# A change to a kernel

A Trainium2 kernel in Tile. Each change is traced through the code before it is run; then its result is given, and at the end why.

## The reference

~~~python
import numpy as np
import jax
import jax.numpy as jnp
def _softmax(x, axis=-1):
    return jax.nn.softmax(x, axis=axis)
def _gelu(x):
    return jax.nn.gelu(x, approximate=True)
def _silu(x):
    return jax.nn.silu(x)
def _sigmoid(x):
    return jax.nn.sigmoid(x)
def _layernorm(x, axis=-1, eps=1e-5):
    m = jnp.mean(x, axis=axis, keepdims=True)
    v = jnp.var(x, axis=axis, keepdims=True)
    return (x - m) / jnp.sqrt(v + eps)
def _scatter_add(tgt, idx, src, axis=0):
    return tgt.at[idx].add(src)
def _segment_sum(src, seg, n):
    return jax.ops.segment_sum(src, seg, n)
kernel_name = 'mk_rec_standalone_d1_rec_0c4865'
def setup_inputs(seed: int = 0):
    np.random.seed(seed)
    _w = jnp.asarray
    def _rec_inputs():
        import jax
        import jax.numpy as jnp
        _rk = jax.random.key(seed)
        r_inputs = -0.000292821 + 1.00034 * jax.random.normal(jax.random.fold_in(_rk, 1), (4096, 32, 64), jnp.float32)
        return r_inputs
    r_inputs = _rec_inputs()
    def _L0_rec_setup():
        import jax, jax.numpy as jnp
        import numpy as np
        F = 32
        def _pair_indices(f):
            i_idx, j_idx = np.triu_indices(f, k=1)
            return (jnp.asarray(i_idx), jnp.asarray(j_idx))
        key = jax.random.key(seed)
        k1, k2 = jax.random.split(key)
        B, D = (2048, 64)
        P = F * (F - 1) // 2
        inputs = jax.random.normal(k1, (B, F, D), dtype=jnp.float32)
        W = jax.random.normal(k2, (P, D, D), dtype=jnp.float32) * (1.0 / np.sqrt(D))
        return {'inputs': inputs, 'W': W}
    _L0_rec_all = _L0_rec_setup()
    _L0_rec_in = {k: v for k, v in _L0_rec_all.items() if k in ('W', )}
    del _L0_rec_all
    return {
        "r_inputs": r_inputs,
        "L0_rec_W": _L0_rec_in["W"],
    }
def reference(r_inputs, L0_rec_W):
    import jax
    import jax.numpy as jnp
    def _L0_rec_ref(inputs, W):
        import jax, jax.numpy as jnp
        import numpy as np
        F = 32
        def _pair_indices(f):
            i_idx, j_idx = np.triu_indices(f, k=1)
            return (jnp.asarray(i_idx), jnp.asarray(j_idx))
        i_idx, j_idx = _pair_indices(F)
        vi = inputs[:, i_idx, :]
        vj = inputs[:, j_idx, :]
        vdotw = jnp.einsum('bpd,pde->bpe', vi, W)
        inter = vdotw * vj
        B = inputs.shape[0]
        return inter.reshape(B, -1)
    y = _L0_rec_ref(r_inputs, L0_rec_W)
    return y
~~~

## The kernel

This version passes the check below.

~~~python
from contextlib import ExitStack
import concourse.bass as bass
import concourse.tile as tile
from concourse import mybir
from concourse.bass import ts
from concourse.masks import make_identity
from concourse._compat import with_exitstack
F32 = mybir.dt.float32
F32R = mybir.dt.float32r
ALU = mybir.AluOpType
P = 128
NPS = 1024
BANK = 512
IG = 4
STORE = 2048
AHEAD = 2
STAGES = 3
@with_exitstack
def pair_bilinear_kernel(
    ctx: ExitStack,
    tc: tile.TileContext,
    x: bass.AP,
    w: bass.AP,
    out: bass.AP,
    F: int,
    D: int,
):
    nc = tc.nc
    B = x.shape[0]
    NT = B // P
    NG = F // IG
    width = [(F - 1 - i) * D for i in range(F)]
    off = [sum(width[:i]) for i in range(F + 1)]
    stores = []
    for i in range(F - 1):
        if stores and off[i + 1] - off[stores[-1][0]] <= STORE:
            stores[-1].append(i)
        else:
            stores.append([i])
    store_of = {i: s for s in stores for i in s}
    const = ctx.enter_context(tc.tile_pool(name="const", bufs=1))
    xpool = ctx.enter_context(tc.tile_pool(name="x", bufs=2))
    ppool = ctx.enter_context(tc.tile_pool(name="parts", bufs=2))
    spool = ctx.enter_context(tc.tile_pool(name="stat", bufs=3))
    opool = ctx.enter_context(tc.tile_pool(name="o", bufs=5))
    ps_t = ctx.enter_context(tc.tile_pool(name="ps_t", bufs=2, space=bass.MemoryType.PSUM))
    ps_m = ctx.enter_context(tc.tile_pool(name="ps_m", bufs=3, space=bass.MemoryType.PSUM))
    ident = const.tile([P, P], F32, tag="ident", name="ident")
    make_identity(nc, ident)
    wm = const.tile([P, off[F - 1]], F32R, tag="wm", name="wm")
    def load_x(t):
        xt = xpool.tile([P, F * D], F32, tag="x", name=f"x_{t}")
        nc.sync.dma_start(out=xt, in_=x[ts(t, P), :])
        return xt
    def stationary(t, g, xt):
        xg = xt[:, ts(g, IG * D)].rearrange("p (i d) -> p i d", d=D)
        parts = ppool.tile([P, IG, 3, D], F32R, tag="parts", name=f"parts_{t}_{g}")
        nc.scalar.copy(parts[:, :, 0, :], xg)
        nc.scalar.copy(parts[:, :, 2, :], parts[:, :, 0, :])
        nc.gpsimd.tensor_tensor(parts[:, :, 1, :], xg, parts[:, :, 0, :], ALU.subtract)
        flat = parts.bitcast(F32).rearrange("p i c d -> p i (c d)")
        st = spool.tile([P, 2, IG, P], F32R, tag="st", name=f"st_{t}_{g}")
        for s in range(2):
            pt = ps_t.tile([P, IG, P], F32, tag="pt", name=f"pt_{t}_{g}_{s}")
            for k in range(IG):
                nc.tensor.transpose(pt[:, k, :], flat[:, k, s * D : s * D + P], ident)
            nc.scalar.copy(st[:, s, :, :], pt)
        return st
    def load_w(q):
        sg = opool.tile([P, STORE], F32, tag="o", name=f"w_{q}")
        for h in range(2):
            i = 2 * q + h
            if width[i]:
                nc.sync.dma_start(
                    out=sg[h * D : (h + 1) * D, : width[i]],
                    in_=w[:, off[i] : off[i] + width[i]],
                )
        return sg
    def split_w(q, sg):
        for h in range(2):
            i = 2 * q + h
            if not width[i]:
                continue
            here, there = slice(h * D, (h + 1) * D), slice((1 - h) * D, (2 - h) * D)
            cols = slice(off[i], off[i] + width[i])
            src = sg[here, : width[i]]
            nc.scalar.copy(wm[here, cols], src)
            eng = nc.vector if h else nc.gpsimd
            eng.tensor_tensor(wm[there, cols], src, wm[here, cols], ALU.subtract)
    steps = [(t, g) for t in range(NT) for g in range(NG)]
    xs = {0: load_x(0)}
    sts, sgs = {}, {}
    for q in range(STAGES):
        sgs[q] = load_w(q)
    for k in range(AHEAD):
        t, g = steps[k]
        sts[k] = stationary(t, g, xs[t])
    osb = None
    for k, (t, g) in enumerate(steps):
        if g == 0 and t + 1 < NT:
            xs[t + 1] = load_x(t + 1)
        if k + AHEAD < len(steps):
            t1, g1 = steps[k + AHEAD]
            sts[k + AHEAD] = stationary(t1, g1, xs[t1])
        xt, st = xs[t], sts.pop(k)
        for i in range(g * IG, min((g + 1) * IG, F - 1)):
            if t == 0 and i % 2 == 0:
                split_w(i // 2, sgs.pop(i // 2))
                if i // 2 + STAGES < F // 2:
                    sgs[i // 2 + STAGES] = load_w(i // 2 + STAGES)
            group = store_of[i]
            o0 = off[group[0]]
            if i == group[0]:
                osb = opool.tile([P, STORE], F32, tag="o", name=f"o_{t}_{i}")
            for c0 in range(0, width[i], NPS):
                n = min(NPS, width[i] - c0)
                pm = ps_m.tile([P, NPS], F32, tag="pm", name=f"pm_{t}_{i}_{c0}")
                for s in range(2):
                    for b0 in range(0, n, BANK):
                        b1 = min(b0 + BANK, n)
                        nc.tensor.matmul(
                            pm[:, b0:b1],
                            st[:, s, i % IG, :],
                            wm[:, off[i] + c0 + b0 : off[i] + c0 + b1],
                            start=s == 0,
                            stop=s == 1,
                        )
                o = off[i] - o0 + c0
                xj = (i + 1) * D + c0
                nc.vector.tensor_tensor(
                    osb[:, o : o + n], pm[:, :n], xt[:, xj : xj + n], ALU.mult
                )
            if i == group[-1]:
                o1 = off[i + 1]
                nc.sync.dma_start(out=out[ts(t, P), o0:o1], in_=osb[:, : o1 - o0])
def kernel(r_inputs, L0_rec_W):
    import numpy as np
    import concourse.bacc as bacc
    from concourse.bass_utils import run_bass_kernel_spmd
    B, F, D = r_inputs.shape
    NP = L0_rec_W.shape[0]
    x = np.ascontiguousarray(r_inputs).reshape(B, F * D)
    w = np.ascontiguousarray(np.transpose(L0_rec_W, (1, 0, 2))).reshape(D, NP * D)
    nc = bacc.Bacc("TRN2", target_bir_lowering=False, num_devices=1)
    x_d = nc.dram_tensor("in_x_dram", x.shape, F32, kind="ExternalInput").ap()
    w_d = nc.dram_tensor("in_w_dram", w.shape, F32, kind="ExternalInput").ap()
    o_d = nc.dram_tensor("out_0_dram", (B, NP * D), F32, kind="ExternalOutput").ap()
    with tile.TileContext(nc) as tc:
        pair_bilinear_kernel(tc, x_d, w_d, o_d, F, D)
    r = run_bass_kernel_spmd(nc, [{"in_x_dram": x, "in_w_dram": w}], core_ids=[0])
    return r.results[0]["out_0_dram"]
~~~

## The check

Each version is built for the chip and then run in the instruction-level simulator with its race detector on. The run must end, and the outputs must be finite and agree with the reference within bounds. A version can fail by a data race, a semaphore race, a deadlock, NaN or inf, wrong values, a read of memory that it has not written, or a refusal by the build. The simulator fills memory that was never written with NaN and refuses most reads of bytes that still belong to an earlier tile. Tile gives a tile its slot at its first write; tiles of one tag take their slots in the order in which the code first writes them, while other ready work may be reordered; a deadlock over slots is found when the kernel is built. The race detector takes semaphore waits and drains, with what follows from them, as order. Queue order serves between TensorE's matmuls and transposes, except in the row-tile case below; on another engine it does not order a compute instruction's write after an earlier compute instruction's read, whatever the distance. It also counts as data races, when nothing orders them, two engines on one PSUM bank and 32-partition quadrant, reads included; two matmuls from different row tiles of one tiling mode into one bank and quadrant; and two Pool instructions in which different Q7 cores both read or both write the same 16 partitions, the cores being counted from each operand's start partition. A wait on an engine's compute instruction covers its earlier compute instructions. Most reads of SBUF or PSUM bytes last written under another tensor's name are refused, padding included.

## Change 1, to the kernel above

~~~diff
--- before.py
+++ after.py
@@ -11,9 +11,12 @@
 P = 128
 NPS = 1024
 BANK = 512
+LO_POOL = ()
 IG = 4
-STORE = 2048
-AHEAD = 2
+STORE = 1984
+LO_AHEAD = 1
+FIRST = 2
+XAHEAD = 6
 STAGES = 3
 @with_exitstack
 def pair_bilinear_kernel(
@@ -39,12 +42,13 @@
             stores.append([i])
     store_of = {i: s for s in stores for i in s}
     const = ctx.enter_context(tc.tile_pool(name="const", bufs=1))
-    xpool = ctx.enter_context(tc.tile_pool(name="x", bufs=2))
+    xpool = ctx.enter_context(tc.tile_pool(name="x", bufs=3))
     ppool = ctx.enter_context(tc.tile_pool(name="parts", bufs=2))
     spool = ctx.enter_context(tc.tile_pool(name="stat", bufs=3))
     opool = ctx.enter_context(tc.tile_pool(name="o", bufs=5))
     ps_t = ctx.enter_context(tc.tile_pool(name="ps_t", bufs=2, space=bass.MemoryType.PSUM))
     ps_m = ctx.enter_context(tc.tile_pool(name="ps_m", bufs=3, space=bass.MemoryType.PSUM))
+    ctx.enter_context(tc.manual_schedule())
     ident = const.tile([P, P], F32, tag="ident", name="ident")
     make_identity(nc, ident)
     wm = const.tile([P, off[F - 1]], F32R, tag="wm", name="wm")
@@ -52,12 +56,14 @@
         xt = xpool.tile([P, F * D], F32, tag="x", name=f"x_{t}")
         nc.sync.dma_start(out=xt, in_=x[ts(t, P), :])
         return xt
-    def stationary(t, g, xt):
-        xg = xt[:, ts(g, IG * D)].rearrange("p (i d) -> p i d", d=D)
+    def split_x(t, g):
+        xg = xs[t][:, ts(g, IG * D)].rearrange("p (i d) -> p i d", d=D)
         parts = ppool.tile([P, IG, 3, D], F32R, tag="parts", name=f"parts_{t}_{g}")
         nc.scalar.copy(parts[:, :, 0, :], xg)
+        nc.gpsimd.tensor_tensor(parts[:, :, 1, :], xg, parts[:, :, 0, :], ALU.subtract)
         nc.scalar.copy(parts[:, :, 2, :], parts[:, :, 0, :])
-        nc.gpsimd.tensor_tensor(parts[:, :, 1, :], xg, parts[:, :, 0, :], ALU.subtract)
+        return parts
+    def transpose_x(t, g, parts):
         flat = parts.bitcast(F32).rearrange("p i c d -> p i (c d)")
         st = spool.tile([P, 2, IG, P], F32R, tag="st", name=f"st_{t}_{g}")
         for s in range(2):
@@ -76,63 +82,85 @@
                     in_=w[:, off[i] : off[i] + width[i]],
                 )
         return sg
-    def split_w(q, sg):
-        for h in range(2):
-            i = 2 * q + h
-            if not width[i]:
-                continue
-            here, there = slice(h * D, (h + 1) * D), slice((1 - h) * D, (2 - h) * D)
-            cols = slice(off[i], off[i] + width[i])
-            src = sg[here, : width[i]]
-            nc.scalar.copy(wm[here, cols], src)
-            eng = nc.vector if h else nc.gpsimd
-            eng.tensor_tensor(wm[there, cols], src, wm[here, cols], ALU.subtract)
-    steps = [(t, g) for t in range(NT) for g in range(NG)]
-    xs = {0: load_x(0)}
-    sts, sgs = {}, {}
-    for q in range(STAGES):
-        sgs[q] = load_w(q)
-    for k in range(AHEAD):
-        t, g = steps[k]
-        sts[k] = stationary(t, g, xs[t])
-    osb = None
-    for k, (t, g) in enumerate(steps):
-        if g == 0 and t + 1 < NT:
-            xs[t + 1] = load_x(t + 1)
-        if k + AHEAD < len(steps):
-            t1, g1 = steps[k + AHEAD]
-            sts[k + AHEAD] = stationary(t1, g1, xs[t1])
-        xt, st = xs[t], sts.pop(k)
-        for i in range(g * IG, min((g + 1) * IG, F - 1)):
-            if t == 0 and i % 2 == 0:
-                split_w(i // 2, sgs.pop(i // 2))
-                if i // 2 + STAGES < F // 2:
-                    sgs[i // 2 + STAGES] = load_w(i // 2 + STAGES)
-            group = store_of[i]
-            o0 = off[group[0]]
-            if i == group[0]:
-                osb = opool.tile([P, STORE], F32, tag="o", name=f"o_{t}_{i}")
-            for c0 in range(0, width[i], NPS):
-                n = min(NPS, width[i] - c0)
-                pm = ps_m.tile([P, NPS], F32, tag="pm", name=f"pm_{t}_{i}_{c0}")
-                for s in range(2):
-                    for b0 in range(0, n, BANK):
-                        b1 = min(b0 + BANK, n)
-                        nc.tensor.matmul(
-                            pm[:, b0:b1],
-                            st[:, s, i % IG, :],
-                            wm[:, off[i] + c0 + b0 : off[i] + c0 + b1],
-                            start=s == 0,
-                            stop=s == 1,
-                        )
-                o = off[i] - o0 + c0
-                xj = (i + 1) * D + c0
-                nc.vector.tensor_tensor(
-                    osb[:, o : o + n], pm[:, :n], xt[:, xj : xj + n], ALU.mult
-                )
-            if i == group[-1]:
-                o1 = off[i + 1]
-                nc.sync.dma_start(out=out[ts(t, P), o0:o1], in_=osb[:, : o1 - o0])
+    def split_w(i):
+        h = i % 2
+        here, there = slice(h * D, (h + 1) * D), slice((1 - h) * D, (2 - h) * D)
+        cols = slice(off[i], off[i] + width[i])
+        src = sgs[i // 2][here, : width[i]]
+        nc.scalar.copy(wm[here, cols], src)
+        eng = nc.gpsimd if i in LO_POOL else nc.vector
+        eng.tensor_tensor(wm[there, cols], src, wm[here, cols], ALU.subtract)
+    def products(t, i, st, osb, o0):
+        for c0 in range(0, width[i], NPS):
+            n = min(NPS, width[i] - c0)
+            pm = ps_m.tile([P, NPS], F32, tag="pm", name=f"pm_{t}_{i}_{c0}")
+            for s in range(2):
+                for b0 in range(0, n, BANK):
+                    b1 = min(b0 + BANK, n)
+                    nc.tensor.matmul(
+                        pm[:, b0:b1],
+                        st[:, s, i % IG, :],
+                        wm[:, off[i] + c0 + b0 : off[i] + c0 + b1],
+                        start=s == 0,
+                        stop=s == 1,
+                    )
+            o = off[i] - o0 + c0
+            xj = (i + 1) * D + c0
+            nc.vector.tensor_tensor(
+                osb[:, o : o + n], pm[:, :n], xs[t][:, xj : xj + n], ALU.mult
+            )
+    NI = F - 1
+    units = [(t, g) for g in range(NG) for t in range(FIRST)]
+    units += [(t, g) for t in range(FIRST, NT) for g in range(NG)]
+    work = []
+    for g in range(NG):
+        for i in range(g * IG, min((g + 1) * IG, NI)):
+            work += [(t, i, g * FIRST + t) for t in range(FIRST)]
+    for k in range(NG * FIRST, len(units)):
+        t, g = units[k]
+        work += [(t, i, k) for i in range(g * IG, min((g + 1) * IG, NI))]
+    xs, parts, sts, sgs, osb = {}, {}, {}, {}, {}
+    def need_x(k):
+        if k < len(units) and units[k][0] not in xs:
+            xs[units[k][0]] = load_x(units[k][0])
+    def need_parts(k):
+        if k < len(units) and k not in parts:
+            parts[k] = split_x(*units[k])
+    def need_st(k):
+        if k < len(units) and k not in sts:
+            sts[k] = transpose_x(*units[k], parts[k])
+    def need_w(q):
+        if q < F // 2 and q not in sgs:
+            sgs[q] = load_w(q)
+    need_x(0)
+    need_w(0)
+    need_x(FIRST - 1)
+    for q in range(1, STAGES):
+        need_w(q)
+    split = -1
+    need_parts(0)
+    need_st(0)
+    last = -1
+    for t, i, k in work:
+        if t < FIRST:
+            while split < min(i + LO_AHEAD, NI - 1):
+                split += 1
+                split_w(split)
+                if split % 2:
+                    need_w(split // 2 + STAGES)
+        if k > last:
+            last = k
+            need_x(k + XAHEAD)
+            need_parts(k + 1)
+            need_st(k + 1)
+            need_parts(k + 2)
+        group = store_of[i]
+        o0, o1 = off[group[0]], off[group[-1] + 1]
+        if i == group[0]:
+            osb[t] = opool.tile([P, STORE], F32, tag="o", name=f"o_{t}_{i}")
+        products(t, i, sts[k], osb[t], o0)
+        if i == group[-1]:
+            nc.sync.dma_start(out=out[ts(t, P), o0:o1], in_=osb[t][:, : o1 - o0])
 def kernel(r_inputs, L0_rec_W):
     import numpy as np
     import concourse.bacc as bacc
~~~

### Trace

1. The diff, hunk by hunk.
 - Constants: `LO_POOL = ()`, `STORE` 2048 to 1984, `LO_AHEAD = 1`, `FIRST = 2`, `XAHEAD = 6`; `AHEAD` goes. Touches the width of tag "o".
 - Pools: `xpool` bufs 2 to 3; `tc.manual_schedule()` entered after the pools.
 - `stationary` becomes `split_x` (tag "parts") and `transpose_x` (tags "st", "pt"); the Pool subtract now precedes the second ACT copy.
 - `split_w` takes one `i`; the subtract goes to VectorE for every `i`.
 - `products` holds the old matmul and multiply loops.
 - The driver uses `units`, `work`, `need_*`; two batch tiles are interleaved while W is split.

2. Space. Bytes per partition: wm 31744·4 = 126976; ident 512; x 8192·3 = 24576; parts 3072·2 = 6144; st 4096·3 = 12288; o 7936·5 = 39680. The sum is 210176. The Trainium skill's SBUF page gives 224 KiB less 16 KiB of descriptor scratch, about 212,800. That leaves about 2,600 bytes, and each size is already a multiple of 128. PSUM is unchanged: pt 1 bank ×2, pm 2 banks ×3, 8 banks.

3. Does 1984 still hold every row group? `width[0]` = 31·64 = 1984, so w_0 and o_t_0 fill the tile exactly. In units of 64 the groups are 0 to 14 alone, then [15,16] = 16+15 = 31, which is 1984 and fits; [17,18] = 27; [19,20] = 23; [21,22,23] = 27; [24..30] = 28. No access passes column 1984.

4. Units and work. For k < 16, `units[k]` = (k%2, k//2), and `g * FIRST + t` gives that k. From k = 16 on the order is t = 2, all g, then t = 3, and so on. Work in the first phase runs (0,0,0), (1,0,1), (0,1,0), (1,1,1), ... (1,30,15). `k > last` fires once per k in ascending order, since g = 7 still has i = 28, 29, 30. Every (t, i) occurs once, so each output column is stored.

5. Tag "x", 3 slots. x_0 and x_1 load first. `need_x(k + 6)` names a new t at k = 10 (unit 16, x_2), taking slot three. At k = 18 (unit 24) x_3 needs a slot; x_0 was last read by unit 14 and x_1 by unit 15, both issued earlier. At k = 26 x_4 takes a slot whose reader is also past. `split_x(k+2)` always finds its t, because the load was requested at k−4 or initially.

6. Tags "parts" and "st". Before the loop: parts 0, st 0. At k = 0: parts 1, st 1, parts 2. At k = 1: st 2, parts 3. At parts 3, parts 1 has already been transposed, so two slots serve. For st, does interleaving demand a fourth? At k = 2g+1 the live tiles are st[2g], st[2g+1], and the new st[2g+2]: three. At k = 2g+2 both old ones have had their last matmul issued before `need_st(2g+3)`. Three slots serve exactly.

7. Tag "o", 5 slots, shared by W staging and outputs: could a wait point at a later instruction? First writes: w_0, w_1, w_2; then split_w(0), split_w(1), w_3; o_0_0, o_1_0; split_w(2); o_0_1. At o_0_1 the live staging tiles are w_1 (row 3 unsplit), w_2, w_3. The slot of w_0 is free after split_w(1); w_3 and o_0_0 and o_1_0 fit in what remains. A strict rotation by index would hand o_0_1 the slot of w_1, whose last reader, split_w(3), comes later on the same VectorE queue. But slots come from a free pool, so o_0_1 takes o_0_0's slot after that store, already issued.
 In general: after an odd split s, live W tiles are s//2+1 to s//2+3; after an even split, s/2 to s/2+2; always three. At most two output tiles are open, one per t. When `need_w` runs, its predecessor has just been fully read, so two W plus two outputs plus the new one is five. In the multi-row groups, say [24..30], osb[0] and osb[1] stay open across i, still 3+2. q reaches 15, then `q < F // 2` stops loads. Every slot wait thus points backward in written order.

8. Does written order make a queue cycle? ACT, VectorE, PE, Pool and Sync each wait only on instructions written earlier: copy before subtract, subtract before matmul, multiply before store. With the order kept as written, no cycle forms. The internals of `manual_schedule` are not printed; no verdict rests on them, beyond semaphores remaining Tile's work.

9. `split_w` on VectorE: for even i, inputs `src` and `wm[here]` both start at partition 0, output at 64; for odd i inputs start at 64, output at 0. The Trainium skill's VectorE page warns of two SBUF inputs starting in different quadrants; here they share one. `i in LO_POOL` on an empty tuple is False. Row 31 is never split, since `NI - 1` = 30; w_15 stages row 30 in partitions 0 to 63 only, and split_w(30) reads just those with width 64.

10. Is wm complete before use? Work item i runs after split_w up to i+1. Both halves of the columns of row i are written, by ACT and VectorE under the name wm.

11. Values. s = 0 pairs (hi, lo) on partitions 0–63 and 64–127; s = 1 pairs (lo, hi). With wm as (whi, wlo) or swapped, the two matmuls sum all four products. `parts` planes 0, 1, 2 are all written before the transposes; the Pool subtract and second ACT copy both only read plane 0, so their swap is harmless.

12. Races. Pool now does only split_x subtracts after the identity work, every operand starting at partition 0, so core k keeps its own 16 partitions. pm and pt live in separate banks. Accumulation starts once per 512-column bank with `start=s == 0`; the second bank of pm has its own.

13. Weighing. The riskiest access is the first write of o_0_1 with five "o" slots in use; it closes because `nc.sync.dma_start(out=out[ts(t, P), o0:o1], ...)` for o_0_0 is already issued and frees a slot. The space margin of about 2,600 bytes is second. No fault was found, so a pass is the forecast.

Verdict before the run: it passes the check (chance of passing: 82 in 100).

### Result

The version passed the check.

## Why change 1 passed

A near version deadlocked:

~~~text
DeadlockException: Deadlock detected!
Tile x_2_823 (needed by I-824, InstDMACopy from kernel.py::57) is waiting for a slot of tag 'x' of pool 'x' (bufs=2); all of that tag's slots are held by x_0_84, x_1_89.
Tile o_0_21_875 (needed by I-881, InstTensorTensor from kernel.py::109) is waiting for a slot of tag 'o' of pool 'o' (bufs=5); all of that tag's slots are held by o_0_19_804, o_1_19_811, w_11_716, w_12_785, w_13_820.
Tile pm_1_22_0_900 (needed by I-901, InstMatmult from kernel.py::100) is waiting for a slot of tag 'pm' of pool 'ps_m' (bufs=3); all of that tag's slots are held by pm_0_21_0_876, pm_0_22_0_894, pm_1_21_0_883.
[cut]
~~~

From that version to this one:

~~~diff
--- before.py
+++ after.py
@@ -43,5 +43,5 @@
     store_of = {i: s for s in stores for i in s}
     const = ctx.enter_context(tc.tile_pool(name="const", bufs=1))
-    xpool = ctx.enter_context(tc.tile_pool(name="x", bufs=2))
+    xpool = ctx.enter_context(tc.tile_pool(name="x", bufs=3))
     ppool = ctx.enter_context(tc.tile_pool(name="parts", bufs=2))
     spool = ctx.enter_context(tc.tile_pool(name="stat", bufs=3))
~~~

The place most easily broken is the load of x_2. `need_x(k + XAHEAD)` reaches unit 16 at k = 10, before the products of row 20 for t = 0. At that point x_0 and x_1 are still needed: `products` reads `xs[t]` through row 30 for both. `xpool = ctx.enter_context(tc.tile_pool(name="x", bufs=3))` gives x_2 a free slot, so its load waits for nothing later.

The near version had `bufs=2`. Its message shows x_2_823 waiting while x_0_84 and x_1_89 hold both slots. The load stands on `nc.sync` ahead of the stores of group [19, 20], whose tiles o_0_19_804 and o_1_19_811 still hold "o" slots beside w_11_716, w_12_785 and w_13_820. So o_0_21_875 gets none, the VectorE multiplies stop, the three pm tiles stay held, and the reads that would release x_0 never come.

The rule comes from the code and the message: with queue order kept as written, a slot wait must not depend on work queued behind it. That `tc.manual_schedule()` keeps Sync in written order is likely; its internals are not printed. Tile found the cycle while building, so that version gives no program.

The trace in hindsight. Step 5 decided it: x_2 at k = 10 is "taking slot three", the point on which the near version broke. It did not follow what a missing slot would block on `nc.sync`.

Step 7's "always three" is false at the end: after split_w(27) only w_14 and w_15 remain, and after split_w(29) only w_15. The slot count only eases. Step 13 called the first write of o_0_1 "the riskiest access"; the near run points to x_2. Step 8 rested on the unprinted `manual_schedule`.

The recounted sum, 210176 bytes with about 2,600 left, holds. The pass settles the "o" and st slot doubts for the build and simulator; a chip run is not run.

To carry over. When a change interleaves two batch tiles and prefetches a third on the queue that also carries stores, count the input tiles live at the prefetch, and check that its slot wait does not stand ahead of the stores that must drain first.
